# A change to a kernel

A Trainium2 kernel in Tile. Each change is traced through the code before it is run; then its result is given, and at the end why.

## The inputs

From the reference program:

~~~python
kernel_name = 'mk_adj_seq_d4_adj_256_b119c5'
~~~

The reference program's inputs, by name, type and shape:

~~~text
x: float32 [3327, 256]
adj: int32 [3327, 3327]
L0_gnn_Wt: float32 [64, 256]
L0_gnn_bt: float32 [64]
L0_gnn_Wa: float32 [1, 64]
L0_gnn_ba: float32 [1]
L0_gnn_Wp: float32 [256, 64]
L0_gnn_bp: float32 [256]
L0_gnn_gamma: float32 [256]
L0_gnn_beta: float32 [256]
L1_gnn_w_qkv: float32 [256, 768]
L1_gnn_w_proj: float32 [256, 256]
L1_gnn_b_proj: float32 [256]
L1_gnn_w1: float32 [256, 1024]
L1_gnn_b1: float32 [1024]
L1_gnn_w2: float32 [1024, 256]
L1_gnn_b2: float32 [256]
L1_gnn_g1: float32 [256]
L1_gnn_be1: float32 [256]
L1_gnn_g2: float32 [256]
L1_gnn_be2: float32 [256]
L2_gnn_w_qkv: float32 [256, 768]
L2_gnn_w_proj: float32 [256, 256]
L2_gnn_b_proj: float32 [256]
L2_gnn_w1: float32 [256, 1024]
L2_gnn_b1: float32 [1024]
L2_gnn_w2: float32 [1024, 256]
L2_gnn_b2: float32 [256]
L2_gnn_g1: float32 [256]
L2_gnn_be1: float32 [256]
L2_gnn_g2: float32 [256]
L2_gnn_be2: float32 [256]
L3_gnn_w_qkv: float32 [256, 768]
L3_gnn_w_proj: float32 [256, 256]
L3_gnn_b_proj: float32 [256]
L3_gnn_w1: float32 [256, 1024]
L3_gnn_b1: float32 [1024]
L3_gnn_w2: float32 [1024, 256]
L3_gnn_b2: float32 [256]
L3_gnn_g1: float32 [256]
L3_gnn_be1: float32 [256]
L3_gnn_g2: float32 [256]
L3_gnn_be2: float32 [256]
~~~

## The kernel

This version passes the check below. Parts that the changes do not touch are left out, as marked.

~~~python
from contextlib import ExitStack
import concourse.bass as bass
import concourse.tile as tile
from concourse import mybir
from concourse.masks import make_identity
from concourse._compat import with_exitstack
FP = mybir.dt.float32
BF = mybir.dt.bfloat16
I32 = mybir.dt.int32
AF = mybir.ActivationFunctionType
ALU = mybir.AluOpType
AX = mybir.AxisListType
PSUM = bass.MemoryType.PSUM
DRAM = bass.MemoryType.DRAM
P = 128
N = 3327
D = 256
HEADS = 8
HD = D // HEADS
FF = 1024
H0 = 64
LAYERS = (1, 2, 3)
EPS = 1e-5
NEG0 = -9000000000000000.0
DROP = -1e30
NONE_LEFT = -5e29
NB = (N + P - 1) // P
ROWS = [min(P, N - i * P) for i in range(NB)]
GROUPS = [list(range(g, min(g + 4, NB))) for g in range(0, NB, 4)]
SW = 1024
SCH = [(c, min(SW, N - c)) for c in range(0, N, SW)]
TB = 4
U32 = mybir.dt.uint32
CAPS = [40, 24, 22, 21, 20, 20, 19, 19, 18, 18, 17, 17, 17,
        16, 16, 15, 15, 15, 14, 14, 13, 13, 12, 12, 11, 10]
LMAX = CAPS[0]
NSEG = 16
SEG = NB * P // NSEG
PADDED = NB * P
KVW = {1: 528, 2: 512, 3: 512}
T1W = 2 * D + LMAX
GS = 4
NBUF = 10
CB = 4
@with_exitstack
def general_path(ctx: ExitStack, tc: tile.TileContext, ins, out: bass.AP):
    nc = tc.nc
    const = ctx.enter_context(tc.tile_pool(name="const", bufs=1))
    dram = ctx.enter_context(tc.tile_pool(name="dram", bufs=1, space=DRAM))
    ps_big = ctx.enter_context(tc.tile_pool(name="ps_big", bufs=2, space=PSUM))
    ps_tr = ctx.enter_context(tc.tile_pool(name="ps_tr", bufs=2, space=PSUM))
    ps_acc = ctx.enter_context(tc.tile_pool(name="ps_acc", bufs=2, space=PSUM))
    small = ctx.enter_context(tc.tile_pool(name="small", bufs=4))
    ident = const.tile([P, P], FP, name="ident")
    make_identity(nc, ident)
    ident_bf = const.tile([P, P], BF, name="ident_bf")
    nc.vector.tensor_copy(ident_bf, ident)
    ones = const.tile([P, P], FP, name="ones")
    nc.vector.memset(ones, 1.0)
    mhalf = const.tile([P, 4], FP, name="mhalf")
    nc.vector.memset(mhalf, -0.5)
    x_sb = const.tile([P, NB, D], FP, name="x_sb")
    nc.vector.memset(x_sb[96:P, NB - 1, :], 0.0)
    mask_dr = [dram.tile([ROWS[i], N], BF, name=f"mask{i}") for i in range(NB)]
    def rsigma(mv, n, name):
        r = small.tile([P, 4], FP, tag="rsig", name=f"rsig_{name}")
        nc.gpsimd.tensor_scalar(r[:, :n], mv[:, :n, 1], EPS, None, ALU.add)
        nc.gpsimd.tensor_tensor(r[:, :n], r[:, :n], mhalf[:, :n], ALU.pow)
        return r
    def moments(views, name):
        mv = small.tile([P, 4, 2], FP, tag="mv", name=f"mv_{name}")
        for j, v in enumerate(views):
            st = small.tile([P, 6], FP, tag="st", name=f"st_{name}_{j}")
# ... lines 74 to 76 left out
    with tc.tile_pool(name="l0", bufs=1) as l0, tc.tile_pool(name="l0w", bufs=2) as l0w:
# ... lines 78 to 81 left out
        row = l0.tile([1, 3 * D + 2 * H0 + 1], FP, name="row")
        at = {}
        o = 0
        for name, n in (("gamma", D), ("beta", D), ("bp", D), ("bt", H0), ("Wa", H0), ("ba", 1)):
            src = ins[f"L0_gnn_{name}"]
            nc.sync.dma_start(row[:, o:o + n], src if len(src.shape) == 2 else src[None, :])
            at[name] = row[:, o:o + n]
# ... lines 89 to 93 left out
        pt = ps_tr.tile([P, TB, P], FP, tag="tr", name="pt_w")
        for c in range(2):
            nc.tensor.transpose(pt[:, c, :H0], wt_raw[:, c * P:(c + 1) * P], ident[:H0, :H0])
            nc.tensor.transpose(pt[:H0, 2 + c, :], wp_raw[:, c, :], ident)
        nc.vector.tensor_copy(wtT, pt[:, 0:2, :H0])
        nc.vector.tensor_copy(wpT.rearrange("h (c p) -> h c p", p=P), pt[:H0, 2:4, :])
        def over_partitions(name, n):
            t = l0.tile([P, n], FP, name=f"b_{name}")
            ps = ps_acc.tile([P, D], FP, tag="acc", name=f"pb_{name}")
            nc.tensor.matmul(ps[:, :n], ones[0:1, :], at[name], start=True, stop=True)
            nc.scalar.copy(t, ps[:, :n])
# ... lines 105 to 111 left out
        for blocks in GROUPS:
            g = blocks[0]
            gr = sum(ROWS[i] for i in blocks)
            pb = ps_big.tile([P, 2, 512], FP, tag="big", name=f"px_{g}")
            for j, i in enumerate(blocks):
                for c in range(2):
                    nc.tensor.transpose(pb[:, c, j * P:j * P + ROWS[i]],
                                        x_sb[:ROWS[i], i, c * P:(c + 1) * P],
                                        ident[:ROWS[i], :ROWS[i]])
            xT = l0w.tile([P, 2, 512], FP, tag="xT", name=f"xT_{g}")
            nc.vector.tensor_copy(xT[:, :, :gr], pb[:, :, :gr])
            for j, i in enumerate(blocks):
# ... lines 124 to 128 left out
                nc.tensor.matmul(ps[:r, :H0], ones[0:1, :r], at["bt"], start=False, stop=True)
                nc.scalar.copy(h_sb[:r, i, :H0], ps[:r, :H0])
# ... lines 131 to 137 left out
        big = [P, NB, H0]
# ... lines 139 to 146 left out
        for i in range(NB):
# ... lines 148 to 156 left out
            for k0 in range(0, NB, 8):
                ks = list(range(k0, min(k0 + 8, NB)))
                pt = ps_tr.tile([P, 8, P], BF, tag="tr", name=f"ptb_{i}_{k0}")
# ... lines 160 to 203 left out
        for i in range(NB):
            r = ROWS[i]
            pt = ps_tr.tile([P, TB, P], FP, tag="tr", name=f"ptn_{i}")
# ... lines 207 to 218 left out
    wts = ctx.enter_context(tc.tile_pool(name="wts", bufs=1))
    mkp = ctx.enter_context(tc.tile_pool(name="mkp", bufs=2))
    scp = ctx.enter_context(tc.tile_pool(name="scp", bufs=2))
    ptp = ctx.enter_context(tc.tile_pool(name="ptp", bufs=4))
    work = ctx.enter_context(tc.tile_pool(name="work", bufs=2))
# ... lines 224 to 226 left out
    def load_weights(L):
        w = {}
        def get(name):
            return ins[f"L{L}_gnn_{name}"]
        cols = work.tile([16, P], FP, tag="cols", name=f"cols_{L}")
# ... lines 232 to 240 left out
        pt = ps_tr.tile([P, TB, P], FP, tag="tr", name=f"ptc_{L}")
# ... lines 242 to 256 left out
        pb = ps_big.tile([P, 2, 512], FP, tag="big", name=f"pn_{L}_{g}")
# ... lines 258 to 264 left out
        hT = work.tile([P, 2, 512], FP, tag="hT", name=f"hT_{L}_{g}")
        norm_T(hT, pb, w["g1"], w["be1"], gr)
        for which, dst in ((0, qT), (1, kT)):
            pq = ps_big.tile([P, 2, 512], FP, tag="big", name=f"pq_{L}_{g}_{which}")
# ... lines 269 to 284 left out
    class Block:
# ... lines 286 to 292 left out
            self.den = small.tile([P, HEADS], FP, tag="den", name=f"den_{self.id}")
        def scores(self, h):
            r, i = self.r, self.i
            p0, c = (h % 4) * HD, h // 4
            S = self.S[h] = scp.tile([P, N], FP, tag="S", name=f"S_{self.id}_{h}")
            part = small.tile([P, len(SCH)], FP, tag="part", name=f"part_{self.id}_{h}")
            for n, (c0, cw) in enumerate(SCH):
                pb = ps_big.tile([P, 2, 512], FP, tag="big", name=f"ps_{self.id}_{h}_{n}")
                pb = pb.rearrange("p a b -> p (a b)")
# ... lines 302 to 314 left out
        def values(self, h):
# ... lines 316 to 318 left out
            S = self.S.pop(h)
# ... lines 320 to 324 left out
            before = None
            for n, ks in enumerate(GROUPS):
                pt = ps_tr.tile([P, TB, P], FP, tag="tr", name=f"pt_{self.id}_{h}_{n}")
# ... lines 328 to 332 left out
                for j0, j1, kr in ((0, full, P), (full, len(ks), ROWS[-1])):
                    if j1 > j0:
                        copy = nc.scalar.copy if n % 2 == 0 else nc.vector.tensor_copy
# ... lines 336 to 338 left out
                before = ks, sT
# ... lines 340 to 344 left out
        def project(self):
            r, w = self.r, self.w
            some = small.tile([P, HEADS], FP, tag="some", name=f"some_{self.id}")
# ... lines 348 to 356 left out
            pt = ps_tr.tile([P, TB, P], FP, tag="tr", name=f"pto_{self.id}")
# ... lines 358 to 365 left out
            nc.tensor.matmul(ps[:r], ones[0:1, :r], w["b_proj"], start=False, stop=True)
            xi = x_sb[:r, self.i, :]
            nc.vector.tensor_add(xi, xi, ps[:r])
        def norm(self):
# ... lines 370 to 374 left out
            pt = ps_tr.tile([P, TB, P], FP, tag="tr", name=f"ptf_{self.id}")
# ... lines 376 to 379 left out
        def up(self):
            r, w = self.r, self.w
            pb = ps_big.tile([P, 2, 512], FP, tag="big", name=f"pu_{self.id}")
            pb = pb.rearrange("p a (b c) -> p (a b) c", c=P)
            for f in range(FF // P):
                for c in range(2):
                    nc.tensor.matmul(pb[:, f, :r], w["w1"][:, c, f * P:(f + 1) * P],
                                     self.fT[:, c, :r], start=(c == 0), stop=(c == 1))
            self.gT = work.tile([P, FF // P, P], FP, tag="gT", name=f"gT_{self.id}")
            for f in range(FF // P):
                nc.scalar.activation(self.gT[:, f, :r], pb[:, f, :r], AF.Gelu_apprx_tanh,
                                     bias=w["b1"][:, f:f + 1])
        def down(self):
            r, w, i = self.r, self.w, self.i
            ps = ps_acc.tile([P, D], FP, tag="acc", name=f"pd_{self.id}")
            for f in range(FF // P):
                nc.tensor.matmul(ps[:r], self.gT[:, f, :r], w["w2"][:, f, :],
                                 start=(f == 0), stop=False)
            nc.tensor.matmul(ps[:r], ones[0:1, :r], w["b2"], start=False, stop=True)
            xi = x_sb[:r, i, :]
            nc.vector.tensor_add(xi, xi, ps[:r])
            if self.L == LAYERS[-1]:
                nc.sync.dma_start(out[i * P:i * P + r, :], xi)
    for L in LAYERS:
        w = load_weights(L)
        for blocks in GROUPS:
            qkv(L, w, blocks)
        late = []
        before = None
        for i in range(NB):
            b = Block(L, w, i)
            for h in range(HEADS):
                scores = b.scores(h)
                if before is not None:
                    pb, ph = before
                    next(scores)
                    next(scores)
                    for _ in pb.values(ph):
                        next(scores, None)
                    if late:
                        late.pop(0)()
                    if ph == HEADS - 1:
                        late = pb.rest()
                for _ in scores:
                    pass
                before = (b, h)
        b, h = before
        for _ in b.values(h):
# ... lines 428 to 431 left out
def kernel_body(ctx: ExitStack, tc: tile.TileContext, ins, out: bass.AP):
    nc = tc.nc
    keep = ctx.enter_context(tc.tile_pool(name="s_keep", bufs=1))
    dram = ctx.enter_context(tc.tile_pool(name="s_dram", bufs=1, space=DRAM))
# ... lines 436 to 443 left out
def sparse_path(ctx, tc, ins, out, dram, flag):
    nc = tc.nc
    const = ctx.enter_context(tc.tile_pool(name="s_const", bufs=1))
    small = ctx.enter_context(tc.tile_pool(name="s_small", bufs=4))
    ident = const.tile([P, P], FP, name="s_ident")
    make_identity(nc, ident)
    ident_bf = const.tile([P, P], BF, name="s_ident_bf")
    nc.vector.tensor_copy(ident_bf, ident)
    ones = const.tile([P, P], FP, name="s_ones")
    nc.vector.memset(ones, 1.0)
    ones_bf = const.tile([P, P], BF, name="s_ones_bf")
    nc.vector.memset(ones_bf, 1.0)
# ... lines 456 to 461 left out
    def rsqrt(var, n, name):
        ve, y, u, t = (small.tile([P, 4], FP, tag="rq" + k, name=f"rq{k}_{name}")[:, :n]
                       for k in "vyut")
        nc.vector.tensor_scalar(ve, var, EPS, None, ALU.add)
        nc.vector.tensor_scalar(u.bitcast(I32), ve.bitcast(I32), 1, None, ALU.logical_shift_right)
        nc.vector.tensor_scalar(y.bitcast(I32), u.bitcast(I32), -1.0, float(0x5F1FFFF9),
                                ALU.mult, ALU.add)
        nc.vector.tensor_mul(u, y, y)
        nc.vector.tensor_mul(u, u, ve)
        nc.vector.tensor_scalar(u, u, -0.703952253, 0.703952253 * 2.38924456, ALU.mult, ALU.add)
# ... lines 472 to 474 left out
        nc.vector.scalar_tensor_tensor(t, u, -10.0 / 3.0, u, ALU.add, ALU.mult)
        nc.vector.tensor_scalar(t, t, 0.375, 1.875, ALU.mult, ALU.add)
        nc.vector.tensor_mul(y, y, t)
        return y
    class Norm:
        def __init__(self, n, name):
            self.n, self.name = n, name
            self.mv = small.tile([P, 4, 2], FP, tag="mv", name=f"mv_{name}")
        def stats(self, j, v):
            st = small.tile([P, 6], FP, tag="st", name=f"st_{self.name}_{j}")
            nc.vector.bn_stats(st, v)
            nc.vector.bn_aggr(self.mv[:, j, :], st)
        def scale(self):
            n = self.n
            self.rs = rsqrt(self.mv[:, :n, 1], n, self.name)
            self.nm = small.tile([P, 4], FP, tag="nm", name=f"nm_{self.name}")
            nc.vector.scalar_tensor_tensor(self.nm[:, :n], self.mv[:, :n, 0], -1.0, self.rs,
                                           ALU.mult, ALU.mult)
        def turn(self, j, v, work, pb):
            xn = work.tile([P, D], FP, tag="xn", name=f"xn_{self.name}_{j}")
            nc.scalar.activation(xn, v, AF.Identity, bias=self.nm[:, j:j + 1],
                                 scale=self.rs[:, j:j + 1])
            for c in range(2):
                nc.tensor.transpose(pb[c][:, j * P:(j + 1) * P], xn[:, c * P:(c + 1) * P], ident)
        def out(self, dst, pb, gain, shift):
            n = self.n * P
            for c in range(2):
                nc.scalar.activation(dst[:, c, :n], pb[c][:, :n], AF.Identity,
                                     bias=shift[:, c:c + 1], scale=gain[:, c:c + 1])
# ... lines 504 to 510 stand in the diff
            nc.sync.dma_start(cols[o:o + n, :], get(L, name).rearrange("(c p) -> c p", p=P))
            at[name] = (o, n)
            o += n
        pt = ps(f"ptc{tag}_{L}")
        nc.tensor.transpose(pt[:, :o], cols[:o, :], ident[:o, :o])
        pv = pool.tile([P, 16], FP, tag="pv" + tag, name=f"pv{tag}_{L}")
        nc.scalar.copy(pv[:, :o], pt[:, :o])
        return {k: pv[:, a:a + n] for k, (a, n) in at.items()}
    def load_qkv(L, pool, ps):
        w = pool.tile([P, 2, 3 * D], FP, tag="w_qkv", name=f"s_w_qkv_{L}")
        nc.sync.dma_start(w, get(L, "w_qkv").rearrange("(c p) n -> p c n", p=P))
        return {"w_qkv": w, **gains(L, ("g1", "be1"), pool, ps, "a")}
    with tc.tile_pool(name="a", bufs=1) as a, tc.tile_pool(name="aw", bufs=2) as aw, \
            tc.tile_pool(name="a_tp", bufs=2, space=PSUM) as a_tp, \
            tc.tile_pool(name="a_ps", bufs=3, space=PSUM) as a_ps, \
            tc.tile_pool(name="a_acc", bufs=1, space=PSUM) as a_acc:
        def bank(name):
            return a_ps.tile([P, 512], FP, tag="bank", name=name)
        seg_i = a.tile([P, SEG], I32, name="seg_i")
        nc.gpsimd.iota(seg_i, pattern=[[1, SEG]], base=1, channel_multiplier=0)
        seg1 = a.tile([P, SEG], BF, name="seg1")
# ... lines 532 to 540 left out
        tri = a.tile([P, P], BF, name="tri")
# ... lines 542 to 561 left out
        row = a.tile([1, nrow], FP, name="s_row")
        o = 0
        for name, n in (("gamma", D), ("beta", D), ("bp", D), ("bt", H0), ("Wa", H0), ("ba", 1)):
            src = ins[f"L0_gnn_{name}"]
            nc.sync.dma_start(row[:, o:o + n], src if len(src.shape) == 2 else src[None, :])
# ... lines 567 to 571 left out
        nd = LMAX + 1
        deg = a.tile([P, NB], FP, name="deg")
        nc.vector.memset(deg, 0.0)
        lists = a.tile([P, NB, LMAX], FP, name="lists")
        OH = a.tile([P, NB, nd], BF, name="OH")
        rest_tri = a.tile([P, P], BF, name="rest_tri")
        nc.vector.tensor_sub(rest_tri, ones_bf, tri)
        places = a_acc.tile([P, 512], FP, tag="places", name="places")
        class Block:
            def __init__(self, i):
                self.i, self.r = i, ROWS[i]
            def load(self):
# ... lines 584 to 587 left out
                self.abf = aw.tile([P, PADDED], BF, tag="abf", bufs=3, name=f"s_abf_{i}")
# ... lines 589 to 592 left out
            def turn(self, aT):
                i = self.i
                for k0 in range(0, NB, 7):
                    ks = list(range(k0, min(k0 + 7, NB)))
                    pt = a_tp.tile([P, 8, P], BF, tag="tp", name=f"s_ptb_{i}_{k0}")
                    for m, k in enumerate(ks):
                        nc.tensor.transpose(pt[:, m, :], self.abf[:, k * P:(k + 1) * P], ident_bf)
                    nc.scalar.copy(aT[:, k0:k0 + len(ks), :], pt[:, :len(ks), :])
# ... lines 601 to 608 left out
            def list(self):
                i, cand = self.i, self.cand
                tmp = aw.tile([P, NSEG, 8], FP, tag="ctmp", name=f"ctmp_{i}")
                nc.vector.scalar_tensor_tensor(tmp, cand, 0.0, off, ALU.is_gt, ALU.mult)
                nc.vector.tensor_add(tmp, cand, tmp)
                c2 = tmp.rearrange("p a b -> p (a b)")
                for k in range(0, LMAX, 8):
                    top = lists[:, i, k:k + 8]
                    nc.vector.max(out=top, in_=c2)
                    if k + 8 < LMAX:
                        nc.vector.match_replace(out=c2, in_to_replace=top, in_values=c2,
                                                imm_value=0.0)
        def setup():
            wtT = a.tile([P, 2, H0], FP, name="s_wtT")
            S.wpT = a.tile([H0, D], FP, name="s_wpT")
            pt, pt2 = bank("s_pt_w"), bank("s_pt_w2")
# ... lines 625 to 631 left out
            for c0 in range(0, nrow, 512):
                cw = min(512, nrow - c0)
                pb = bank(f"s_pb_row_{c0}")
# ... lines 635 to 644 left out
            def x_turn(g):
                blocks = GROUPS[g]
                xT = aw.tile([P, 2, 512], FP, tag="hT", name=f"s_xT_{g}")
                for c in range(2):
                    pb = bank(f"s_px_{g}_{c}")
# ... lines 650 to 682 left out
            S.fold = a.tile([P, H0], FP, name="s_fold")
# ... lines 684 to 690 left out
            S.hsum = a.tile([P, H0], FP, name="s_hsum")
# ... lines 692 to 697 left out
        class Group:
# ... lines 699 to 702 left out
                self.pc = a_acc.tile([P, 512], FP, tag="den", name=f"s_pc_{g}")
            def sums(self, half, aT):
                c0 = half * 2 * P
                for k in range(NB):
                    r = ROWS[k]
                    nc.tensor.matmul(self.pa[:, c0:c0 + 2 * P], S.hs[:r, k, :P], aT[:r, k, :],
                                     start=(k == 0), stop=(k == NB - 1))
                    nc.tensor.matmul(self.pc[:H0 + 1, c0:c0 + 2 * P], S.hs[:r, k, P:], aT[:r, k, :],
                                     start=(k == 0), stop=(k == NB - 1))
            def steps(self):
# ... lines 713 to 715 left out
            def copy(self):
                g, w = self.g, self.n * P
                self.sa = aw.tile([P, 512], FP, tag="sa", bufs=1, name=f"s_sa_{g}")
                self.sc = aw.tile([H0 + 1, 512], FP, tag="sc", bufs=1, name=f"s_sc_{g}")
                nc.scalar.copy(self.sa[:, :w], self.pa[:, :w])
                nc.scalar.copy(self.sc[:, :w], self.pc[:H0 + 1, :w])
            def back(self):
                g, n, b0 = self.g, self.n, self.blocks[0]
                pb = bank(f"s_pback_{g}").rearrange("p (b d) -> p b d", d=P)
                for j in range(n):
                    nc.tensor.matmul(pb[:, j, :H0 + 1], self.sc[:, j * P:(j + 1) * P],
                                     ident[:H0 + 1, :H0 + 1], start=True, stop=False)
                    nc.tensor.matmul(pb[:, j, :H0], self.sa[:, j * P:(j + 1) * P], S.fold,
                                     start=False, stop=True)
                self.acc = aw.tile([P, 4, H0 + 1], FP, tag="acc", bufs=1, name=f"s_acc_{g}")
                nc.scalar.copy(self.acc[:, :n, :], pb[:, :n, :H0 + 1])
# ... lines 732 to 770 left out
            def mix(self):
                g, n, b0, acc = self.g, self.n, self.blocks[0], self.acc
# ... lines 773 to 787 left out
            def project(self):
                g, n = self.g, self.n
                pt = bank(f"s_ptn_{g}")
# ... lines 791 to 803 left out
            def add(self):
                b0 = self.blocks[0]
                self.n0 = Norm(self.n, f"l0_{self.g}")
                for k, ps in enumerate(self.ps):
                    xg = x_sb[:, b0 + 2 * k:b0 + 2 * k + 2, :]
                    nc.vector.tensor_add(xg, xg, ps)
                for j, i in enumerate(self.blocks):
                    self.n0.stats(j, x_sb[:, i, :])
                self.n0.scale()
            def norm(self):
# ... lines 814 to 824 left out
            def turn1(self):
                g = self.g
                self.hT = aw.tile([P, 2, 512], FP, tag="hT", name=f"s_hT_{g}")
                pb = [bank(f"s_pn_{g}_{c}") for c in range(2)]
# ... lines 829 to 831 left out
            def qkv(self, j0):
                if j0 == 0:
                    self.ql = aw.tile([P, 4, D + LMAX], FP, tag="ql", name=f"ql_{self.g}")
                for j in range(j0, min(j0 + 2, self.n)):
                    i = self.blocks[j]
                    pk, pq = bank(f"s_pk_{i}"), bank(f"s_pq_{i}")
                    for ps, c0, c1 in ((pk, D, 3 * D), (pq, 0, D)):
                        for c in range(2):
                            nc.tensor.matmul(ps[:, :c1 - c0], self.hT[:, c, j * P:(j + 1) * P],
                                             S.w1["w_qkv"][:, c, c0:c1],
                                             start=(c == 0), stop=(c == 1))
                    kvr = aw.tile([P, 2 * D], FP, tag="kvr", name=f"s_kvr_{i}")
                    nc.scalar.copy(kvr, pk)
                    nc.scalar.mul(self.ql[:, j, :D], pq[:, :D], -HD ** -0.5)
                    nc.scalar.dma_start(kv[1][1 + i * P:1 + (i + 1) * P, :2 * D], kvr)
            def store(self):
                n, b0 = self.n, self.blocks[0]
                nc.vector.tensor_copy(self.ql[:, :n, D:].bitcast(I32), lists[:, b0:b0 + n, :])
                rows = t1[b0 * P:(b0 + n) * P, :].rearrange("(b p) c -> p b c", p=P)
                nc.scalar.dma_start(rows[:, :, :D], x_sb[:, b0:b0 + n, :])
                nc.scalar.dma_start(rows[:, :, D:], self.ql[:, :n, :])
# ... lines 853 to 855 left out
        groups = [Group(g) for g in range(len(GROUPS))]
        blk = [Block(i) for i in range(NB)]
        pairs = {}
        def some(n):
            for _ in range(n):
                if late:
                    late.pop(0)()
        def turn(i):
            if i % 2 == 0:
                pairs[i // 2] = aw.tile([P, NB, 2 * P], BF, tag="aT", name=f"s_aT_{i}")
            c0 = i % 2 * P
            blk[i].turn(pairs[i // 2][:, :, c0:c0 + P])
        def sums(i):
            groups[i // 4].sums(i % 4 // 2, pairs.pop(i // 2))
            if i % 4 == 3 or i == NB - 1:
                late.extend(groups[i // 4].steps())
        blk[0].load()
        for i in range(NB):
# ... lines 874 to 879 left out
            elif i % 2 == 0:
                sums(i - 1)
            k = 1 if i < NB - 2 else 2
            some(k)
            blk[i].candidates()
            some(k)
            blk[i].list()
            some(k)
        sums(NB - 1)
        some(3)
        before = a.tile([P, nd], FP, name="before")
        nc.vector.tensor_copy(before, places[:, :nd])
# ... lines 892 to 894 left out
        nc.vector.tensor_copy(more[0][:, :nd - 1], before[:, 1:])
# ... lines 896 to 902 left out
        nc.vector.tensor_mul(t, OH, more[:, None, :].to_broadcast([P, NB, nd]))
        r2 = a.tile([P, NB], FP, name="r2")
        nc.vector.tensor_reduce(r2, t, AX.X, ALU.add)
        nc.vector.tensor_add(rank, rank, r2)
        some(2)
        wide = a.tile([P, NB, KVW[1] - 2 * D], FP, name="wide")
        nc.vector.tensor_copy(wide, rank[:, :, None].to_broadcast(list(wide.shape)))
        nc.scalar.dma_start(kv[1][1:, 2 * D:].rearrange("(b p) c -> p b c", p=P), wide)
        some(1)
        hib = aw.tile([P, NB, NB], BF, tag="abf", bufs=3, name="hib")
        lim = a.tile([P, NB], FP, name="lim")
        nc.vector.tensor_scalar(lim, num[:, :NB], 1.0, float(P), ALU.add, ALU.mult)
        rank_b = rank[:, :, None].to_broadcast([P, NB, NB])
        nc.vector.tensor_tensor(hib, rank_b, lim[:, None, :].to_broadcast([P, NB, NB]), ALU.is_ge)
        hi = a.tile([P, NB], FP, name="hi")
        nc.vector.tensor_reduce(hi, hib, AX.X, ALU.add)
        lo = a.tile([P, NB], BF, name="lo")
        nc.vector.scalar_tensor_tensor(lo, hi, -float(P), rank, ALU.mult, ALU.add)
        num_bf = a.tile([P, P], BF, name="num_bf")
        nc.vector.tensor_copy(num_bf, num)
        some(1)
        oh_lo = aw.tile([P, NB, P], BF, tag="v", name="oh_lo")
        nc.vector.tensor_tensor(oh_lo, num_bf[:, None, :].to_broadcast([P, NB, P]),
                                lo[:, :, None].to_broadcast([P, NB, P]), ALU.is_equal)
        ids = aw.tile([P, NB, 2, NB], BF, tag="abf", bufs=3, name="ids")
        nc.vector.tensor_tensor(hib, num[:, None, :NB].to_broadcast([P, NB, NB]),
                                hi[:, :, None].to_broadcast([P, NB, NB]), ALU.is_equal)
        nc.vector.tensor_mul(ids[:, :, 0, :], hib, num[:, :NB, None].to_broadcast([P, NB, NB]))
        nc.vector.tensor_scalar(ids[:, :, 1, :], hib, part, None, ALU.mult)
        pp = bank("pp_perm")
# ... lines 933 to 938 left out
        nc.vector.scalar_tensor_tensor(pf[:, :NB], pf[:, :NB], float(P), pf[:, NB:],
                                       ALU.mult, ALU.add)
        nc.vector.tensor_copy(perm, pf[:, :NB])
        some(len(late))
        full = aw.tile([P, NB, LMAX], FP, tag="v", name="full")
        nc.vector.tensor_scalar(full, lists, 0.0, None, ALU.is_gt)
        cnt = a.tile([P, NB], FP, name="cnt")
        nc.vector.tensor_reduce(cnt, full, AX.X, ALU.add)
        bad = a.tile([P, NB], FP, name="bad")
        nc.vector.tensor_tensor(bad, deg, cnt, ALU.not_equal)
        worst = const.tile([P, 1 + nd], FP, name="worst")
        nc.vector.memset(worst, 0.0)
        nc.vector.tensor_reduce(worst[:, 0:1], bad, AX.X, ALU.add)
        first = [min([b for b in range(NB) if CAPS[b] <= d], default=NB) for d in range(nd)]
        top = a.tile([1, nd], FP, name="top")
        d = 0
        while d < nd:
            e = d
            while e < nd and first[e] == first[d]:
                e += 1
            nc.vector.memset(top[:, d:e], float(P * first[d]))
            d = e
        nc.vector.tensor_tensor(worst[0:1, 1:], more[0:1, :], top, ALU.is_gt)
        nc.vector.tensor_scalar(worst[0:1, 1:2], before[0:1, 0:1], 1.0, None, ALU.is_gt)
    big = ctx.enter_context(tc.tile_pool(name="b1", bufs=1))
    wts = ctx.enter_context(tc.tile_pool(name="b_wts", bufs=1))
    ring = ctx.enter_context(tc.tile_pool(name="b_ring", bufs=NBUF))
# ... lines 966 to 1007 stand in the diff
            t = t[:, :GS * W].rearrange("p (s c) -> p s c", c=W)
            for s in range(n):
                k = 2 * D + s0 + s
                nc.gpsimd.indirect_dma_start(
                    out=t[:, s, :], out_offset=None, in_=kv[L],
                    in_offset=bass.IndirectOffsetOnAxis(ap=t2[:, b, k:k + 1].bitcast(U32), axis=0))
            self.tiles[b, s0] = t
        def scores(self, b, s0):
            L, S = self.L, CAPS[b]
# ... lines 1017 to 1106 stand in the diff
                    for e in range(2):
# ... lines 1108 to 1125 stand in the diff
                    c["n1"].stats(j, x[j])
            def qkv(j):
                b = blocks[j]
                pk, pq = c["pk", j], c["pq", j] = bank(f"pk_{L}_{b}"), bank(f"pq_{L}_{b}")
                for ps, c0, c1 in ((pk, D, 3 * D), (pq, 0, D)):
                    for e in range(2):
                        nc.tensor.matmul(ps[:, :c1 - c0], c["hT"][:, e, j * P:(j + 1) * P],
                                         nxt["w_qkv"][:, e, c0:c1], start=(e == 0), stop=(e == 1))
            def keep(j):
                b = blocks[j]
                kvr = work.tile([P, 2 * D], FP, tag="kvr", name=f"kvr_{L}_{b}")
                nc.scalar.copy(kvr, c["pk", j])
                nc.scalar.mul(t2[:, b, D:2 * D], c["pq", j][:, :D], -HD ** -0.5)
                nc.scalar.dma_start(kv[L + 1][b * P:(b + 1) * P, :], kvr)
            def store(j):
                b = blocks[j]
                r = ROWS[b]
# ... lines 1143 to 1164 stand in the diff
                        after.append(lambda j=j: qkv(j + 1))
# ... lines 1166 to 1193 stand in the diff
    for L in LAYERS:
        nxt = load_qkv(L + 1, wts, bank) if L < LAYERS[-1] else None
        Layer(L, w, nxt).run()
        if nxt is not None:
            w = load_rest(L + 1)
    total = const.tile([P, 1], FP, name="total")
    nc.vector.tensor_scalar(least, least, 1e30, None, ALU.is_gt)
    nc.vector.tensor_reduce(total, least, AX.X, ALU.add)
    nc.vector.tensor_add(worst[:, 0:1], worst[:, 0:1], total)
    pw = bank("pw_flag")
    nw = worst.shape[1]
    nc.tensor.matmul(pw[:, :nw], ones, worst, start=True, stop=True)
    nc.vector.tensor_reduce(total[0:1, :], pw[0:1, :nw], AX.X, ALU.add)
    nc.vector.tensor_scalar(total[0:1, :], total[0:1, :], 0.0, None, ALU.is_gt)
    nc.vector.tensor_copy(flag, total[0:1, :])
_L0 = ["Wt", "bt", "Wa", "ba", "Wp", "bp", "gamma", "beta"]
_LN = ["w_qkv", "w_proj", "b_proj", "w1", "b1", "w2", "b2", "g1", "be1", "g2", "be2"]
_INS = ["x", "adj"] + [f"L0_gnn_{n}" for n in _L0] + [f"L{i}_gnn_{n}" for i in (1, 2, 3) for n in _LN]
def kernel(**inputs):
# ... lines 1213 to 1228 left out
~~~

## The check

Each version is built for the chip and then run in the instruction-level simulator with its race detector on. The run must end, and the outputs must be finite and agree with the reference within bounds. A version can fail by a data race, a semaphore race, a deadlock, NaN or inf, wrong values, a read of memory that it has not written, or a refusal by the build. The simulator fills memory that was never written with NaN and refuses most reads of bytes that still belong to an earlier tile. Tile gives a tile its slot at its first write; tiles of one tag take their slots in the order in which the code first writes them, while other ready work may be reordered; a deadlock over slots is found when the kernel is built.

## Change 1, to the kernel above

~~~diff
--- before.py
+++ after.py
@@ -504,7 +504,7 @@
     def get(L, name):
         return ins[f"L{L}_gnn_{name}"]
     def gains(L, names, pool, ps, tag):
-        cols = pool.tile([16, P], FP, tag="cols" + tag, name=f"cols{tag}_{L}")
+        cols = pool.tile([16, P], FP, tag="cols", name=f"cols{tag}_{L}")
         o, at = 0, {}
         for name in names:
             n = get(L, name).shape[0] // P
@@ -966,42 +966,59 @@
     work = ctx.enter_context(tc.tile_pool(name="b_work", bufs=2))
     one = ctx.enter_context(tc.tile_pool(name="b_one", bufs=1))
     ps_o = ctx.enter_context(tc.tile_pool(name="b_ps_o", bufs=2, space=PSUM))
-    ps_b = ctx.enter_context(tc.tile_pool(name="b_ps_b", bufs=6, space=PSUM))
+    ps_y = ctx.enter_context(tc.tile_pool(name="b_ps_y", bufs=2, space=PSUM))
+    ps_b = ctx.enter_context(tc.tile_pool(name="b_ps_b", bufs=4, space=PSUM))
     t2 = big.tile([P, NB, T1W], FP, name="t2")
-    pad = big.tile([P, NB, LMAX], FP, name="pad")
+    pad = big.tile([P, NB, LMAX], BF, name="pad")
     least = big.tile([P, HEADS], FP, name="least")
     nc.vector.memset(least, 0.0)
+    bp3 = big.tile([96, D], BF, name="bp3")
+    nc.vector.memset(bp3, 0.0)
     def bank(name):
         return ps_b.tile([P, 512], FP, tag="b", name=name)
     def load_rest(L):
-        w = gains(L, ("g2", "be2", "b1"), wts, bank, "b")
+        w = gains(L, ("g2", "be2", "b1", "b2"), wts, bank, "b")
         for name, c, n in (("w_proj", 2, D), ("w1", 2, FF), ("w2", 8, D)):
             w[name] = wts.tile([P, c, n], FP, tag=name, name=f"s_{name}_{L}")
             nc.sync.dma_start(w[name], get(L, name).rearrange("(c p) n -> p c n", p=P))
-        w["row"] = wts.tile([1, 2 * D], FP, tag="row", name=f"s_row_{L}")
-        for k, name in enumerate(("b_proj", "b2")):
-            nc.sync.dma_start(w["row"][:, k * D:(k + 1) * D], get(L, name)[None, :])
+        room = work.tile([P, 2 * D], FP, tag="kvr", name=f"s_row_{L}")
+        row, part3 = room[:96, :D], room[:96, D:D + D // 2].bitcast(BF)
+        nc.vector.memset(row, 0.0)
+        for p in (0, 32, 64):
+            nc.sync.dma_start(row[p:p + 1, :], get(L, "b_proj")[None, :])
+        for p in (0, 32, 64):
+            nc.vector.tensor_copy(part3, row)
+            nc.vector.tensor_copy(bp3[p:p + 1, :], part3[p:p + 1, :])
+            if p < 64:
+                nc.vector.tensor_sub(row, row, part3)
         return w
     def gather_rows(b):
         nc.gpsimd.indirect_dma_start(
             out=t2[:, b, :], out_offset=None, in_=t1,
             in_offset=bass.IndirectOffsetOnAxis(ap=perm[:, b:b + 1].bitcast(U32), axis=0))
+    ORDER = list(range(NB - 1, -1, -1))
+    CHUNK = {}
+    for k, b in enumerate(ORDER):
+        first = k // CB * CB
+        CHUNK[b] = ORDER[first:first + CB]
+    slots = {b: [(b, s) for s in range(0, CAPS[b], GS)] for b in ORDER}
     class Layer:
         def __init__(self, L, w, nxt):
             self.L, self.w, self.nxt = L, w, nxt
-            self.groups = [(b, s) for b in range(NB) for s in range(0, CAPS[b], GS)]
+            self.groups = [g for b in ORDER for g in slots[b]]
             self.issued = 0
-            self.tiles = {}
+            self.tiles, self.sc, self.po = {}, {}, {}
             self.rows = 0
             self.short, self.long = [], []
+            self.rate = self.credit = 0.0
         def issue(self):
             if self.issued == len(self.groups):
                 return
             L, W = self.L, KVW[self.L]
             b, s0 = self.groups[self.issued]
             self.issued += 1
-            while L == 1 and self.rows < min(NB, b + 3):
-                gather_rows(self.rows)
+            while L == 1 and self.rows < min(NB, ORDER.index(b) + 3):
+                gather_rows(ORDER[self.rows])
                 self.rows += 1
             n = min(GS, CAPS[b] - s0)
             t = ring.tile([P, GS * KVW[1]], FP, tag="kv", name=f"kv_{L}_{b}_{s0}")
@@ -1017,90 +1034,108 @@
             n = min(GS, S - s0)
             t = self.tiles[b, s0]
             if s0 == 0:
-                self.sc = work.tile([P, LMAX, HEADS], FP, tag="sc", name=f"sc_{L}_{b}")
+                self.sc[b] = work.tile([P, LMAX, HEADS], FP, tag="sc", name=f"sc_{L}_{b}")
                 if L == 1:
                     nc.vector.tensor_scalar(pad[:, b, :S],
                                             t2[:, b, 2 * D:2 * D + S].bitcast(I32),
                                             0.0, -DROP, ALU.is_equal, ALU.mult)
             k = t[:, :n, :D]
             nc.vector.tensor_mul(k, k, t2[:, b, None, D:2 * D].to_broadcast([P, n, D]))
-            nc.vector.tensor_reduce(self.sc[:, s0:s0 + n, :],
+            nc.vector.tensor_reduce(self.sc[b][:, s0:s0 + n, :],
                                     k.rearrange("p s (h d) -> p s h d", d=HD), AX.X, ALU.add)
             if L == 1:
                 nc.scalar.copy(t2[:, b, 2 * D + s0:2 * D + s0 + n].bitcast(I32), t[:, :n, 2 * D])
         def softmax(self, b):
             L, S = self.L, CAPS[b]
-            sc = self.sc[:, :S, :]
+            sc = self.sc[b][:, :S, :]
             mx = small.tile([P, 1], FP, tag="mx", name=f"mx_{L}_{b}")
             nc.vector.tensor_tensor_reduce(
                 sc, sc, pad[:, b, :S, None].to_broadcast([P, S, HEADS]), 1.0, -DROP,
                 ALU.add, ALU.min, mx)
             nc.scalar.activation(sc, sc, AF.Exp, bias=mx, scale=-1.0)
+        def weights(self, b):
+            L, S = self.L, CAPS[b]
+            sc = self.sc[b][:, :S, :]
+            den = small.tile([P, HEADS], FP, tag="den", name=f"den_{L}_{b}")
+            nc.vector.tensor_reduce(den, sc.rearrange("p s h -> p h s"), AX.X, ALU.add)
+            nc.vector.reciprocal(den, den)
+            nc.vector.tensor_mul(sc, sc, den[:, None, :].to_broadcast([P, S, HEADS]))
+            nc.vector.tensor_max(least, least, den)
         def values(self, b, s0):
             L, S = self.L, CAPS[b]
             n = min(GS, S - s0)
             t = self.tiles.pop((b, s0))
             if s0 == 0:
-                self.po = ps_o.tile([P, 512], FP, tag="o", name=f"po_{L}_{b}")
+                self.po[b] = ps_o.tile([P, 512], FP, tag="o", name=f"po_{L}_{b}")
             v = t[:, :n, D:2 * D].rearrange("p s (h d) -> p s h d", d=HD)
-            nc.vector.tensor_mul(v, v, self.sc[:, s0:s0 + n, :, None].to_broadcast([P, n, HEADS, HD]))
-            for s in range(n):
-                nc.tensor.matmul(self.po[:, :D], ident, t[:, s, D:2 * D],
-                                 start=(s0 + s == 0), stop=(s0 + s == S - 1))
+            vw = work.tile([P, GS * D], FP, tag="vw", bufs=3, name=f"vw_{L}_{b}_{s0}")
+            nc.vector.tensor_mul(
+                vw[:, :n * D].rearrange("p (s h d) -> p s h d", h=HEADS, d=HD), v,
+                self.sc[b][:, s0:s0 + n, :, None].to_broadcast([P, n, HEADS, HD]))
+            for s in range(0, n, 2):
+                m = min(2, n - s) * D
+                nc.tensor.matmul(self.po[b][:, :m], ident, vw[:, s * D:s * D + m],
+                                 start=(s0 + s == 0), stop=(s0 + s + 2 >= S),
+                                 skip_group_check=True)
             self.issue()
-        def sums(self, b):
-            L, S = self.L, CAPS[b]
-            den = small.tile([P, HEADS], FP, tag="den", name=f"den_{L}_{b}")
-            nc.vector.tensor_reduce(den, self.sc[:, :S, :].rearrange("p s h -> p h s"),
-                                    AX.X, ALU.add)
-            nc.vector.reciprocal(den, den)
-            nc.vector.tensor_max(least, least, den)
-            self.short += self.block(b, self.po, den)
-        def block(self, b, po, den):
+            if s0 + GS >= S:
+                self.short += self.block(b)
+        def block(self, b):
             L, w, c = self.L, self.w, {}
             x = t2[:, b, :D]
-            if b % CB == 0:
-                self.n2 = Norm(min(CB, NB - b), f"f{L}_{b}")
+            chunk = CHUNK[b]
+            if b == chunk[0]:
+                self.n2 = Norm(len(chunk), f"f{L}_{b}")
             n2 = self.n2
-            def mean():
-                c["o"] = work.tile([P, D], FP, tag="o", name=f"o_{L}_{b}")
-                nc.vector.tensor_mul(c["o"].rearrange("p (h d) -> p h d", d=HD),
-                                     po[:, :D].rearrange("p (h d) -> p h d", d=HD),
-                                     den[:, :, None].to_broadcast([P, HEADS, HD]))
+            po = self.po.pop(b)
+            def copy():
+                c["o"] = work.tile([P, 2 * D], FP, tag="o", name=f"o_{L}_{b}")
+                nc.scalar.copy(c["o"], po)
             def turn():
                 pt = bank(f"pto_{L}_{b}")
                 for k in range(2):
-                    nc.tensor.transpose(pt[:, k * P:(k + 1) * P], c["o"][:, k * P:(k + 1) * P], ident)
+                    for h in range(2):
+                        k0 = h * D + k * P
+                        nc.tensor.matmul(pt[:, k * P:(k + 1) * P], c["o"][:, k0:k0 + P], ident,
+                                         start=(h == 0), stop=(h == 1))
                 c["oT"] = work.tile([P, 2 * P], FP, tag="oT", name=f"oT_{L}_{b}")
                 nc.scalar.copy(c["oT"], pt[:, :2 * P])
             def project():
                 ps = c["ps"] = bank(f"ppr_{L}_{b}")
-                nc.tensor.matmul(ps[:, :D], ones[0:1, :], w["row"][:, :D], start=True, stop=False)
+                nc.tensor.matmul(ps[:, :D], ones_bf[:96, :], bp3, start=True, stop=False)
                 for k in range(2):
                     nc.tensor.matmul(ps[:, :D], c["oT"][:, k * P:(k + 1) * P], w["w_proj"][:, k, :],
                                      start=False, stop=(k == 1))
             def add():
                 nc.vector.tensor_add(x, x, c["ps"][:, :D])
-                n2.stats(b % CB, x)
-                if b % CB == CB - 1 or b == NB - 1:
-                    self.long += self.chunk(b // CB * CB, n2)
-            return [mean, turn, project, add]
-        def chunk(self, b0, n2):
+                n2.stats(chunk.index(b), x)
+                if b == chunk[-1]:
+                    self.long += self.chunk(chunk, n2)
+                    at = ORDER.index(b) + 1
+                    turns = sum(len(slots[i]) + 1 for i in ORDER[at:at + CB])
+                    self.rate = len(self.long) / max(turns, 1)
+            return [copy, turn, project, add]
+        def chunk(self, blocks, n2):
             L, w, nxt = self.L, self.w, self.nxt
-            blocks = list(range(b0, min(b0 + CB, NB)))
             n = len(blocks) * P
+            b0 = blocks[0]
             x = [t2[:, b, :D] for b in blocks]
+            js = range(len(blocks))
             c = {}
-            def turn(norm, tag):
-                c[tag] = [bank(f"p{tag}_{L}_{b0}_{k}") for k in range(2)]
-                for j in range(len(blocks)):
-                    norm.turn(j, x[j], work, c[tag])
-            def to_hT(norm, tag, gain, shift):
-                c["hT"] = one.tile([P, 2, CB * P], FP, tag="hT", name=f"{tag}T_{L}_{b0}")
-                norm.out(c["hT"], c[tag], gain, shift)
+            def both(*fs):
+                return lambda: [f() for f in fs]
+            def turns(key, tag):
+                def turn(j):
+                    if j == 0:
+                        c[tag] = [bank(f"p{tag}_{L}_{b0}_{k}") for k in range(2)]
+                    c[key].turn(j, x[j], work, c[tag])
+                return [both(*(lambda j=j: turn(j) for j in js[k:k + 2])) for k in js[::2]]
+            def cols(tag):
+                return one.tile([P, 2, CB * P], FP, tag="hT", name=f"{tag}T_{L}_{b0}")
+            def to_hT(key, tag, gain, shift):
+                c["hT"] = cols(tag)
+                c[key].out(c["hT"], c[tag], gain, shift)
             def up(f0):
-                if f0 == 0:
-                    c["gT"] = one.tile([P, FF // P, CB * P], FP, tag="gT", name=f"gT_{L}_{b0}")
                 c["pu"] = [bank(f"pu_{L}_{b0}_{f}") for f in (f0, f0 + 1)]
                 for k in range(2):
                     f = f0 + k
@@ -1108,18 +1143,35 @@
                         nc.tensor.matmul(c["pu"][k][:, :n], w["w1"][:, e, f * P:(f + 1) * P],
                                          c["hT"][:, e, :n], start=(e == 0), stop=(e == 1))
             def gelu(f0):
+                g = c["gT", f0] = work.tile([P, 2, CB * P], FP, tag="gT", name=f"gT_{L}_{b0}_{f0}")
                 for k in range(2):
                     f = f0 + k
-                    nc.scalar.activation(c["gT"][:, f, :n], c["pu"][k][:, :n], AF.Gelu_apprx_tanh,
+                    nc.scalar.activation(g[:, k, :n], c["pu"][k][:, :n], AF.Gelu_apprx_tanh,
                                          bias=w["b1"][:, f:f + 1])
-            def down(j):
-                ps = c["pd", j] = bank(f"pd_{L}_{b0}_{j}")
-                nc.tensor.matmul(ps[:, :D], ones[0:1, :], w["row"][:, D:], start=True, stop=False)
-                for f in range(FF // P):
-                    nc.tensor.matmul(ps[:, :D], c["gT"][:, f, j * P:(j + 1) * P], w["w2"][:, f, :],
-                                     start=False, stop=(f == FF // P - 1))
+            def down(f0):
+                if f0 == 0:
+                    c["py"] = [ps_y.tile([P, 512], FP, tag="y", name=f"py_{L}_{b0}_{k}")
+                               for k in range(2)]
+                g = c.pop(("gT", f0))
+                for k in range(2):
+                    for e in range(2):
+                        f = f0 + k
+                        nc.tensor.matmul(c["py"][e][:, :n], w["w2"][:, f, e * P:(e + 1) * P],
+                                         g[:, k, :n], start=(f == 0), stop=(f == FF // P - 1))
+            def shift():
+                c["yT"] = cols("y")
+                for e in range(2):
+                    nc.scalar.activation(c["yT"][:, e, :n], c["py"][e][:, :n], AF.Identity,
+                                         bias=w["b2"][:, e:e + 1])
+            def back(j0):
+                pb = c["pd", j0] = bank(f"pd_{L}_{b0}_{j0}")
+                for j in js[j0:j0 + 2]:
+                    for e in range(2):
+                        k = (j - j0) * D + e * P
+                        nc.tensor.transpose(pb[:, k:k + P], c["yT"][:, e, j * P:(j + 1) * P], ident)
             def add(j):
-                nc.vector.tensor_add(x[j], x[j], c["pd", j][:, :D])
+                k = j % 2 * D
+                nc.vector.tensor_add(x[j], x[j], c["pd", j // 2 * 2][:, k:k + D])
                 if nxt is not None:
                     if j == 0:
                         c["n1"] = Norm(len(blocks), f"n{L}_{b0}")
@@ -1143,22 +1195,18 @@
                 nc.gpsimd.indirect_dma_start(
                     out=out, in_=t2[:r, b, :D], in_offset=None,
                     out_offset=bass.IndirectOffsetOnAxis(ap=perm[:r, b:b + 1].bitcast(U32), axis=0))
-            def both(*fs):
-                return lambda: [f() for f in fs]
-            js = range(len(blocks))
-            steps = [n2.scale, lambda: turn(n2, "f"), lambda: to_hT(n2, "f", w["g2"], w["be2"]),
-                     lambda: up(0)]
-            for f in (2, 4, 6):
-                steps.append(both(lambda f=f: gelu(f - 2), lambda f=f: up(f)))
-            steps += [lambda: gelu(6), lambda: down(0)]
-            for j in js:
-                after = [lambda j=j: add(j)]
-                if j + 1 < len(blocks):
-                    after.insert(0, lambda j=j: down(j + 1))
-                steps.append(both(*after))
+            c["n2"] = n2
+            steps = [n2.scale, *turns("n2", "f"), lambda: to_hT("n2", "f", w["g2"], w["be2"]),
+                     lambda: up(0), both(lambda: gelu(0), lambda: up(2)),
+                     both(lambda: gelu(2), lambda: down(0)), lambda: up(4),
+                     both(lambda: gelu(4), lambda: down(2)), lambda: up(6),
+                     both(lambda: gelu(6), lambda: down(4)), lambda: down(6), shift, lambda: back(0)]
+            if len(blocks) > 2:
+                steps.append(lambda: back(2))
+            steps += [lambda j=j: add(j) for j in js]
             if nxt is not None:
-                steps += [lambda: c["n1"].scale(), lambda: turn(c["n1"], "n"),
-                          lambda: to_hT(c["n1"], "n", nxt["g1"], nxt["be1"]), lambda: qkv(0)]
+                steps += [lambda: c["n1"].scale(), *turns("n1", "n"),
+                          lambda: to_hT("n1", "n", nxt["g1"], nxt["be1"]), lambda: qkv(0)]
                 for j in js:
                     after = [lambda j=j: keep(j)]
                     if j + 1 < len(blocks):
@@ -1166,28 +1214,35 @@
                     steps.append(both(*after))
             else:
                 for j in js:
-                    steps += [lambda: None, lambda j=j: store(j)]
+                    steps += [lambda j=j: store(j)]
             return steps
         def some(self):
             if self.short:
                 self.short.pop(0)()
-            for _ in range(1 if len(self.long) < 12 else 2):
+            self.credit = min(self.credit + self.rate, 4.0)
+            while self.credit >= 1.0:
+                self.credit -= 1.0
                 if self.long:
                     self.long.pop(0)()
         def run(self):
             for _ in range(NBUF):
                 self.issue()
-            for b in range(NB):
-                starts = list(range(0, CAPS[b], GS))
-                for s in starts:
-                    self.scores(b, s)
+            before = []
+            for b in ORDER + [None]:
+                now = slots[b] if b is not None else []
+                for k in range(max(len(now), len(before))):
+                    if k < len(now):
+                        self.scores(*now[k])
+                    if k == 0 and before:
+                        self.weights(before[0][0])
+                    if k < len(before):
+                        self.values(*before[k])
                     self.some()
-                self.softmax(b)
-                if self.long:
-                    self.long.pop(0)()
-                for s in starts:
-                    self.values(b, s)
-                self.sums(b)
+                if b is not None:
+                    self.softmax(b)
+                    self.some()
+                before = now
+            self.rate = 1.0
             while self.short or self.long:
                 self.some()
     w = load_rest(1)
~~~

### Trace

1. The hunks in order.
   - `gains`: the `cols` tag loses its suffix.
   - Pools: `ps_y` takes 2 banks and `ps_b` falls from 6 to 4. `pad` becomes BF. `bp3` [96, D] BF is new.
   - `load_rest`: `b2` goes through `gains`; `b_proj` is split into three bf16 parts through a `kvr` slot.
   - `ORDER`, `CHUNK`, `slots`: blocks run from 25 down to 0.
   - `issue`, `scores`, `softmax`, `weights`, `values`: `sc` and `po` are per block; weights are normalised before the values; `vw` is new.
   - `block`: `copy`, `turn`, `project` with `bp3`.
   - `chunk`: `down` goes through `py`, then `shift`, `back`, `add`.
   - `some` and `run`: a credit rate, and scores of one block interleaved with values of the one before.

2. `cols`. Rows used in `load_rest` are 2+2+8+2 = 14, within 16. In `wts` (bufs=1) the `a` and `b` tiles now share one slot. Each is last read by its transpose into `pt`, and the kept result sits in `pv` + tag, still separate. No later read of `cols` remains, so this closes.

3. PSUM: 2 + 2 + 4 = 8 banks, the whole of the memory; the `a_*` pools belong to a `with` whose body ends before `b1` opens. It fits.

4. `bp3`. `row` is zeroed on 96 partitions, then rows 0, 32 and 64 are loaded. `part3` is 128 fp32 columns seen as 256 bf16, equal to `row`'s width. Trip p=0 stores the high part, p=32 the next, p=64 the last. `ones_bf[:96, :]` with `bp3` sums the three parts in fp32 PSUM, and the other rows are zero from `memset(bp3, 0.0)`. Start partitions 0, 32, 64 match on both operands. This closes.

5. Ring of `NBUF` = 10. `scores(now[k])` needs its tile already in `self.tiles`. Issued groups are 10 plus values done, so the need is len(before) + k − min(k, len(before)) < 10.
   - First block (25, cap 10, 3 groups): k=2 gives 2.
   - Middle (block 12 has 5 groups, block 13 has 4): k=4 gives 4.
   - Last (block 0 has 10 groups, block 1 has 6): k=9 gives 6+9−6 = 9.
   
   It holds, with one to spare. Slot reuse follows `values` order, and the tile's last reader is the `vw` multiply.

6. Gathers: `ORDER.index(b) + 3` keeps `gather_rows(ORDER[...])` ahead of the group that reads its index columns. The first trip gathers blocks 25, 24, 23. `sc` (bufs=2): block b and its predecessor are live; the one before that has had its last `values`. Closed.

7. `values`. The first matmul covers columns 0..511 with `start`, as n ≥ 2 for S ≥ 10. An odd S, such as 11, ends with 256 columns added to the first half. `copy` takes all 512, and `turn` adds the halves through `ident`. Arithmetic agrees.

8. `chunk`. Chunks are [25..22], …, [5..2], [1, 0]. `up(2)` follows `gelu(0)`, `gelu(2)` precedes `down(0)`, and `gelu(4)` takes gT's first slot after `down(0)`. `yT` shares tag `hT` with bufs=1; `up(6)`, the last reader of `hT`, precedes `shift`. `py` accumulates f=0..7 per bank, `start` only at f=0. `back(0)` and `back(2)` hold two banks until the adds a few turns later; meanwhile a short list allocates `pto` and `ppr`, and with at least four turns per block a fifth bank does not come before `add(1)`. No cycle is visible.

9. `pad` in BF. The write is `0.0, -DROP, ALU.is_equal, ALU.mult`, so a masked place gets 1e30 rounded to bf16. Now 1e30 / 2^99 = 1.57772, and 0.57772 × 128 = 73.95, which rounds to 74. The stored value is 1.578125 × 2^99 = 1.000255e30, above 1e30. Does that matter? For a row with at least one real neighbour no: the minimum is the real score, and `exp(mx - 1.000255e30)` is 0, as before.

10. For a row with only masked places: `tensor_tensor_reduce(..., 1.0, -DROP, ALU.add, ALU.min, mx)` carries `-DROP` as the fp32 starting value of the minimum, by its place among the operands. Every sum is 1.000255e30 (a score of ordinary size is absorbed), so `mx` = min(1e30, 1.000255e30) = 1e30. Then `activation(sc, sc, AF.Exp, bias=mx, scale=-1.0)` sees 1e30 − 1.000255e30 = −2.55e26 and gives 0 in every place. With an FP `pad` both numbers were the same, the exponent was 0 and each place gave 1. The new `den` is 0.

11. Is there such a row? `PADDED` is 26 × 128 = 3328 and N = 3327, so one row is no node. `worst[0:1, 1:2]` flags `before[0:1, 0:1]` only when above 1.0: `more` starts from `before[:, 1:]`, so `before[0]` reads as the count of degree-zero rows, and exactly one is tolerated. `store` writes only `t2[:r, ...]` with `ROWS[25]` = 127, so that row is sorted to partition 127 of block 25. Its list comes from `nc.vector.max` over empty candidates, zeros, and `is_equal` 0 masks every one of the 10 places. The filling of `abf` is left out, but these printed uses agree on a degree-zero pad row.

12. Following block 25, the first in `ORDER`, layer 1. In `weights`, `reciprocal(den, den)` of 0 gives inf, and `tensor_mul(sc, sc, den...)` gives 0 × inf = NaN on partition 127. `vw` is NaN there. The matmul with `ident` sums over partitions, and the Trainium skill's matmul is `lhsT.T @ rhs`, so 0 × NaN enters every output row: all 128 rows of block 25 become NaN. They go through `add` into `x`, then into `kv[2]` and, in `store`, into `out`.

13. Does the flag rescue it? `tensor_max(least, least, den)` takes inf in layer 1, and the last lines send `least > 1e30` to `flag`. Layer 2 has NaN queries in block 25, so `den` is NaN and the maximum may lose the inf. Even if the flag is set and the general path writes finite values over the output, inf and NaN have already arisen on the way.

14. Weighing. The ring (step 5), the banks (step 8) and the bias split (step 4) close. The one fault is the bf16 `pad` against the fp32 start value `-DROP`: an empty row's sum of weights becomes 0. It depends on values, not on schedule, and is met in the first block of layer 1. The remaining doubt is the start-value reading of `-DROP` and the left-out padding of the last row. The forecast is NaN or inf.

Verdict before the run: it produces NaN or inf (chance of passing: 13 in 100).

### Result

The version produced NaN or inf.

~~~text
NonfiniteError: den_1_25_4826 has 80 nonfinite elements, 0.78125%
~~~

## Trying a fix

Steps 9 to 12 found it. The message's `den_1_25` is layer 1, block 25; its 80 elements are 10 places times 8 heads of partition 127, 1 in 128. Pad and start value must be one number, exact in bf16, with `pad` kept BF.

~~~diff
--- before.py
+++ after.py
@@ -1039,5 +1039,5 @@
                     nc.vector.tensor_scalar(pad[:, b, :S],
                                             t2[:, b, 2 * D:2 * D + S].bitcast(I32),
-                                            0.0, -DROP, ALU.is_equal, ALU.mult)
+                                            0.0, 2.0 ** 100, ALU.is_equal, ALU.mult)
             k = t[:, :n, :D]
             nc.vector.tensor_mul(k, k, t2[:, b, None, D:2 * D].to_broadcast([P, n, D]))
@@ -1051,5 +1051,5 @@
             mx = small.tile([P, 1], FP, tag="mx", name=f"mx_{L}_{b}")
             nc.vector.tensor_tensor_reduce(
-                sc, sc, pad[:, b, :S, None].to_broadcast([P, S, HEADS]), 1.0, -DROP,
+                sc, sc, pad[:, b, :S, None].to_broadcast([P, S, HEADS]), 1.0, 2.0 ** 100,
                 ALU.add, ALU.min, mx)
             nc.scalar.activation(sc, sc, AF.Exp, bias=mx, scale=-1.0)
~~~

2^100 is exact in bf16 and fp32 and absorbs an ordinary score. The empty row gets exponent 0, weights 1 and `den` 10, so its reciprocal is finite. Real rows keep their own minimum, and masked places still give 0. Space and order are unchanged. The remaining risk is a fault past block 25 that the early stop hid, in the feed-forward steps, the `least` flag or a race; the trace found none there. Chance of passing: 88 in 100.

The patched version passed the check.

The run confirms that the check passes once mask entry and start value are one bf16-exact number; the patched version was not run on a chip. The try's "must be one number, exact in bf16" is stricter than the code asks: a start value at or above the rounded entry also lets the minimum take the entry itself. The patch cures the fault, keeps `pad` in BF and adds no order. It gives up no printed part of the change. The untouched hunks passed only together with it, so none is proven alone. Uses of `DROP` in left-out lines were not edited, and the printed ones show no other place to mend.

## Why change 1 failed

The deciding rule is arithmetic in the code: the start value of the minimum must not lie below the mask entry as bf16 holds it. Otherwise an empty row's `mx` is the start value and not its own entry, and the two do not cancel. Here bf16 rounded 1e30 up; an entry rounded down, or one that bf16 holds exactly, would have cancelled. In the earlier kernel `pad` was FP, so both numbers were the same fp32 value and the empty row summed to 10. If a chip's reciprocal of 0 also gives inf, NaN would reach all of block 25 through the identity matmul.

The trace in hindsight. The forecast was right. Steps 9 and 10 decided it: the rounded mask against the fp32 start value. Step 11 placed the empty row partly by inference from left-out lines, and the share in the message agrees with one such row.

One remark is false: step 5's "with one to spare". The need at block 0 is 9 and must stay below 10, so `NBUF` = 10 is just enough and 9 would fail; that the ring holds is still right.

The results settle the doubt on the role of `-DROP` as start value and bear out an empty row, both open in step 14. The bank argument of step 8 was only sketched; the patched version shares that code and passed. The NaN spread of step 12 and the rescue of step 13 were not tested by any run.

To carry over. When a mask buffer is narrowed to bf16, compare its rounded value with every constant that meets it elsewhere. The start value of a minimum must not lie below the rounded entry; one number that is exact in bf16 for both is a simple way to ensure that. Work through a row in which every place is masked.
